# A change to a kernel

A Trainium2 kernel in raw Bass. Each change is traced through the code before it is run; then its result is given, and at the end why.

## The kernel

This version passes the check below.

~~~python
from contextlib import ExitStack
from itertools import combinations
import concourse.bass as bass
from concourse import mybir
F32 = mybir.dt.float32
F16 = mybir.dt.float16
I16 = mybir.dt.int16
F32R = mybir.dt.float32r
I32 = mybir.dt.int32
ALU = mybir.AluOpType
ACT = mybir.ActivationFunctionType
P = 128
QUAD = 32
PER_GRAM = P // QUAD
N_PAIRED = 10
N_SINGLE = 2
N_LONG = 1
WARM_UP = 72
TABLE_RING = 3
TABLE_K = 8
HALF = 4
QUARTER = 2
HOT_RING = 5
SPLIT_RING = 3
LONG_K = 10
ACT_SINGLE = ((7,), (7,), (3, 7))
ACT_PAIR = ((7,), (3, 7))
IN_FLIGHT = 2
ONE_HOT_ROWS = 2048
SIDE = 2
RUNS_A_GROUP = 2
FIRST_RUNS = 2
KEEP_WARM = 8
def pair_slots(feat):
    cols = feat - 1
    tiles = 3
    extra = cols - 2 * tiles * PER_GRAM
    short = [extra + 1 + tiles * (PER_GRAM - 1 - r) for r in range(PER_GRAM)]
    long = [cols + 1 - tiles * (PER_GRAM - r) for r in range(PER_GRAM)]
    free_row = [min(long[r] + tiles - 1, QUAD - 1 - (short[r] + tiles - 1)) for r in range(PER_GRAM)]
    free_row[-1] = QUAD - (short[-1] + tiles - 1)
    extra_row = free_row[-1] - extra
    assert extra >= 0 and cols < QUAD
    for r in range(PER_GRAM):
        assert free_row[r] >= long[r] + tiles - 1 and free_row[r] + short[r] + tiles - 1 <= QUAD - (r < PER_GRAM - 1)
    assert extra_row >= long[-1] + extra - 1
    return tiles, extra, short, long, free_row, extra_row
def plan_tables(vocab):
    least = min(vocab)
    assert least % TABLE_K == 0 and least * LONG_K // TABLE_K < ONE_HOT_ROWS
    small = [f for f in range(len(vocab)) if vocab[f] == least]
    longer = [f for f in range(len(vocab)) if vocab[f] * TABLE_K == least * LONG_K]
    def runs_without(one_hot):
        runs = []
        for f in range(len(vocab)):
            if f in one_hot:
                continue
            if runs and runs[-1][-1] == f - 1 and len(runs[-1]) < 4:
                runs[-1].append(f)
            else:
                runs.append([f])
        return runs
    choices = [(fs, long) for fs in combinations(small, N_SINGLE + N_PAIRED) for long in combinations(longer, N_LONG)]
    one_hot, long = min(choices, key=lambda c: len(runs_without(c[0] + c[1])))
    return one_hot[:N_SINGLE] + long + one_hot[N_SINGLE:], runs_without(one_hot + long)
def dlrm_tower_kernel(nc, bottom_t, ids, ids_t, tables, w1_ab, w1_tiles, w2, b2, w3, out):
    B, FEAT = ids.shape
    D = bottom_t.shape[0]
    N1, N2 = w2.shape
    CHUNKS = B // P
    COLS = FEAT - 1
    TILES, EXTRA, SHORT, LONG, FREE_ROW, EXTRA_ROW = pair_slots(FEAT)
    STAGE = EXTRA + TILES
    GROUPS = P // PER_GRAM
    BANKS = 4
    BANK = 512
    K1 = N1 // P
    loaded, without = plan_tables([t.shape[0] for t in tables])
    N_ALL = len(loaded)
    ALONE = N_SINGLE + N_LONG
    groups = [(n,) for n in range(ALONE)] + [(n, n + 1) for n in range(ALONE, N_ALL, 2)]
    FULL = len(groups)
    TP = tables[loaded[0]].shape[0] // TABLE_K
    TP16 = TP // 16 * 16
    blocks = [tables[loaded[of[0]]].shape[0] // TP for of in groups]
    quarters = [blocks[g] // QUARTER for g in range(FULL)]
    halves = [-(-blocks[g] // HALF) for g in range(FULL)]
    QUARTERS_BY = [sum(quarters[:g + 1]) for g in range(FULL)]
    HALVES_BY = [sum(halves[:g + 1]) for g in range(FULL)]
    half_quarters = [QUARTERS_BY[g] - quarters[g] + min((h + 1) * HALF // QUARTER, quarters[g])
                     for g in range(FULL) for h in range(halves[g])]
    act_blocks = [ACT_SINGLE[g] if g < ALONE else ACT_PAIR[(g - ALONE) % 2] for g in range(FULL)]
    ACT_HOT_BY = [sum(map(len, act_blocks[:g + 1])) for g in range(FULL)]
    DVE_HOT_BY = [sum(blocks[:g + 1]) - ACT_HOT_BY[g] for g in range(FULL)]
    PAIRS_BY = [sum(len(of) > 1 for of in groups[:g + 1]) for g in range(FULL)]
    LAST = CHUNKS - 1
    sizes = [[16, 16]] * CHUNKS
    gram_units = []
    for c in range(CHUNKS):
        for u, n in enumerate(sizes[c]):
            gram_units.append((c, sum(sizes[c][:u]), n, len(gram_units) % BANKS))
    UNITS_BY = [sum(len(sizes[b]) for b in range(c + 1)) for c in range(CHUNKS)]
    runs = [list(without) for c in range(CHUNKS)]
    end_run = runs[LAST].pop()
    runs[LAST] += [end_run[:-1], end_run[-1:]]
    RUNS = [len(runs[c]) for c in range(CHUNKS)]
    LATE_RUNS = [2 * (c == LAST) for c in range(CHUNKS)]
    early = [(c, i) for c in range(2) for i in range(RUNS[c])]
    early_in = [min(FIRST_RUNS + j // RUNS_A_GROUP, FULL - 1) for j in range(len(early))]
    assert RUNS[0] % 2 == 0 and sum(g == FULL - 1 for g in early_in) <= RUNS_A_GROUP
    slot = {f: i for i, f in enumerate(f for run in runs[0] for f in run)}
    pt_order = [(c, i) for c in range(CHUNKS) for i in range(RUNS[c])]
    with ExitStack() as ctx:
        def sb(name, shape, dt=F32):
            return ctx.enter_context(nc.sbuf_tensor(name, shape, dt))
        def ps(name, shape):
            return ctx.enter_context(nc.psum_tensor(name, shape, F32))
        def sem(name):
            return ctx.enter_context(nc.semaphore(name))
        ids_sb = sb("ids_sb", [P, CHUNKS * FEAT], I32)
        ids_b = sb("ids_b", [P, TABLE_RING, 2, B], I16)
        row_i = sb("row_i", [P, TABLE_K + LONG_K], I32)
        row_f = sb("row_f", [P, TABLE_K + LONG_K])
        tbl = sb("tbl", [P, TABLE_RING, 2 * TABLE_K, D])
        high = sb("high", [P, SPLIT_RING, 2, HALF, D], F32R)
        low = sb("low", [P, SPLIT_RING, 2, HALF, D], F32R)
        hot = sb("hot", [P, HOT_RING, QUARTER, 2, B], F32R)
        rows = sb("rows", [P, 2, len(slot), D])
        ET = sb("ET", [P, CHUNKS, P // SIDE, QUAD, SIDE])
        Z = sb("Z", [P, 2, 2 * STAGE, P])
        W1Z = sb("W1Z", [P, TILES, N1])
        W1A_B = sb("W1A_B", [P, 2, N1])
        W2S = sb("W2S", [P, K1, N2])
        W3S = sb("W3S", [P, N2])
        b2_sb = sb("b2_sb", [P, N2])
        ident = sb("ident", [P, P])
        ones = sb("ones", [1, P])
        warm = sb("warm", [P, P], F16)
        botT = sb("botT", [P, CHUNKS, P])
        H1T = sb("H1T", [P, K1, P])
        H2 = sb("H2", [P, N2])
        y = sb("y", [P, CHUNKS])
        pT = [ps(f"pT{i}", [P, BANK]) for i in range(2)]
        pG = ps("pG", [P, BANKS * BANK])
        pH = ps("pH", [P, K1 * P])
        pF = ps("pF", [P, N2])
        spare_use = (LAST, RUNS[LAST] - 2)
        pH_last = pT[pt_order.index(spare_use) % 2]
        pF_last = pT[1 - pt_order.index(spare_use) % 2][:, 0:N2]
        ids_in = sem("ids_in")
        tbl_in = [sem(f"tbl_in_{n}") for n in range(N_ALL)]
        ids_b_in = [sem(f"ids_b_in_{n}") for n in range(N_ALL)]
        tbl_half_in = sem("tbl_half_in")
        bot_in = sem("bot_in")
        w1ab_in = sem("w1ab_in")
        weights_in = sem("weights_in")
        w1z_in = sem("w1z_in")
        rows_in = [[sem(f"rows_in_{c}_{i}") for i in range(RUNS[c])] for c in range(CHUNKS)]
        ident_zero = sem("ident_zero")
        ident_done = sem("ident_done")
        row_i_done = sem("row_i_done")
        row_f_done = sem("row_f_done")
        high_done = sem("high_done")
        low_done = sem("low_done")
        hot_done = sem("hot_done")
        away_done = sem("away_done")
        hot_act_done = sem("hot_act_done")
        quarters_used = sem("quarters_used")
        first_looked_up = sem("first_looked_up")
        end_moved = sem("end_moved")
        lookup_moved = sem("lookup_moved")
        pads_done = sem("pads_done")
        w1ab_done = sem("w1ab_done")
        transposed = sem("transposed")
        et_act = sem("et_act")
        et_dve = sem("et_dve")
        grams = sem("grams")
        z_act = sem("z_act")
        z_dve = sem("z_dve")
        packed = [sem(f"packed_{c}") for c in range(CHUNKS)]
        packed_pool = sem("packed_pool")
        packed_act = sem("packed_act")
        warm_done = sem("warm_done")
        dense1 = sem("dense1")
        z_zeroed = sem("z_zeroed")
        ones_done = sem("ones_done")
        h1_done = sem("h1_done")
        dense2 = sem("dense2")
        h2_done = sem("h2_done")
        y_done = sem("y_done")
        out_done = sem("out_done")
        block = ctx.enter_context(nc.Block())
        def mover(i):
            return (et_dve, et_act)[i % 2]
        def moved_until(c, i):
            return sum(len(range(i % 2, RUNS[b], 2)) for b in range(c)) + i // 2 + 1
        def transposed_until(c, i):
            return sum(RUNS[:c]) + i + 1
        def units_of(c):
            return range(UNITS_BY[c] - len(sizes[c]), UNITS_BY[c])
        def unit_before(k):
            return k - BANKS if k >= BANKS else None
        def lookup_bank(g, m):
            at = (g % 2 * 2 + m) * BANK
            return pG[:, at:at + B]
        def table_blocks(g, ks):
            count = len(groups[g])
            if count == 1:
                return tbl[0:TP, g % TABLE_RING, ks, :]
            return tbl[0:TP, g % TABLE_RING, :, :].rearrange("p (m k) d -> p m k d", m=count)[:, :, ks, :]
        def half_blocks(part, g, h):
            count, slot_of = len(groups[g]), (HALVES_BY[g] - halves[g] + h) % SPLIT_RING
            n = min(HALF, blocks[g] - h * HALF)
            return part[0:TP, slot_of, 0, 0:n, :] if count == 1 else part[0:TP, slot_of, 0:count, 0:n, :]
        def hot_block(g, k):
            q = (QUARTERS_BY[g] - quarters[g] + k // QUARTER) % HOT_RING
            return hot[0:TP, q, k % QUARTER, 0:len(groups[g]), :]
        def row_number(g, k):
            return row_f[0:TP, TABLE_K * (blocks[g] > TABLE_K) + k:TABLE_K * (blocks[g] > TABLE_K) + k + 1]
        def wait_half_free(eng, g, h):
            before = HALVES_BY[g] - halves[g] + h - SPLIT_RING
            if before >= 0:
                eng.wait_ge(quarters_used, half_quarters[before])
        def wait_hot_free(eng, g, k):
            before = QUARTERS_BY[g] - quarters[g] + k // QUARTER - HOT_RING
            if before >= 0:
                eng.wait_ge(quarters_used, before + 1)
        def pack(eng, c, r):
            n = SHORT[r] + TILES - 1
            return eng.dma_start(Z[QUAD * r + FREE_ROW[r]:QUAD * r + FREE_ROW[r] + n, c % 2, STAGE + EXTRA:2 * STAGE, :],
                                 Z[QUAD * r:QUAD * r + n, c % 2, EXTRA:STAGE, :])
        def pack_extra(eng, c):
            at = P - QUAD
            return eng.dma_start(Z[at + EXTRA_ROW:at + EXTRA_ROW + EXTRA, c % 2, STAGE + EXTRA:STAGE + 2 * EXTRA, :],
                                 Z[at:at + EXTRA, c % 2, 0:EXTRA, :])
        @block.sync
        def _(sp):
            sp.dma_start(ids_sb[:, :], ids.rearrange("(p c) f -> p (c f)", c=CHUNKS)).then_inc(ids_in, 16)
            for g, members in enumerate(groups):
                if g >= TABLE_RING:
                    sp.wait_ge(hot_done, DVE_HOT_BY[g - TABLE_RING])
                    sp.wait_ge(away_done, ACT_HOT_BY[g - TABLE_RING])
                    sp.wait_ge(low_done, HALVES_BY[g - TABLE_RING])
                for m, n in enumerate(members):
                    f = loaded[n]
                    sp.dma_start(ids_b[:, g % TABLE_RING, m, :], ids_t[f:f + 1, :].to_broadcast([P, B])
                                 ).then_inc(ids_b_in[n], 16)
                for m, n in enumerate(members):
                    if g < TABLE_RING and n >= IN_FLIGHT:
                        sp.wait_ge(tbl_in[n - IN_FLIGHT], 32)
                    t = tables[loaded[n]].rearrange("(p k) d -> p k d", k=blocks[g])
                    for ks in ((slice(0, HALF), slice(HALF, TABLE_K)) if n == 0 else (slice(0, blocks[g]),)):
                        landed = tbl_half_in if ks.stop < TABLE_K else tbl_in[n]
                        to = slice(m * TABLE_K + ks.start, m * TABLE_K + ks.stop)
                        sp.dma_start(tbl[0:TP16, g % TABLE_RING, to, :], t[0:TP16, ks, :]).then_inc(landed, 16)
                        sp.dma_start(tbl[TP16:TP, g % TABLE_RING, to, :], t[TP16:TP, ks, :]).then_inc(landed, 16)
            sp.dma_start(W1A_B[:, :, :], w1_ab).then_inc(w1ab_in, 16)
            sp.dma_start(botT[:, :, :], bottom_t.rearrange("d (c p) -> d c p", c=CHUNKS)).then_inc(bot_in, 16)
            sp.dma_start(W1Z[:, :, :], w1_tiles).then_inc(w1z_in, 16)
            sp.dma_start(b2_sb[:, :], b2.rearrange("(a n) -> a n", a=1).to_broadcast([P, N2])).then_inc(weights_in, 16)
            sp.dma_start(W2S[:, :, :], w2.rearrange("(k p) n -> p k n", p=P)).then_inc(weights_in, 16)
            sp.dma_start(W3S[:, :], w3.rearrange("n a -> a n").to_broadcast([P, N2])).then_inc(weights_in, 16)
            for c in range(CHUNKS):
                sp.wait_ge(z_dve, UNITS_BY[c])
                sp.wait_ge(z_act, UNITS_BY[c])
                for r in range(PER_GRAM if 0 < c < LAST else PER_GRAM // 2):
                    pack(sp, c, r).then_inc(packed[c], 16)
                if 0 < c < LAST:
                    pack_extra(sp, c).then_inc(packed[c], 16)
                if c == 0:
                    pack(sp, c, PER_GRAM // 2).then_inc(packed[c], 16)
            sp.wait_ge(y_done, CHUNKS)
            sp.dma_start(out.rearrange("(p c) a -> p (c a)", c=CHUNKS), y[:, :]).then_inc(out_done, 16)
            sp.wait_ge(out_done, 16)
        @block.gpsimd
        def _(pool):
            pool.wait_ge(ident_zero, 1)
            pool.affine_select(out=ident[:, :], in_=ident[:, :], compare_op=ALU.not_equal, fill=1.0,
                               base=0, pattern=[[-1, P]], channel_multiplier=1).then_inc(ident_done, 1)
            pool.iota(row_i[:, 0:TABLE_K], pattern=[[1, TABLE_K]], base=0, channel_multiplier=TABLE_K).then_inc(row_i_done, 1)
            pool.iota(row_i[:, TABLE_K:], pattern=[[1, LONG_K]], base=0, channel_multiplier=LONG_K).then_inc(row_i_done, 1)
            pool.wait_ge(ids_in, 16)
            for c in range(CHUNKS):
                for i, run in enumerate(runs[c]):
                    if c >= 2:
                        pool.wait_ge(transposed, transposed_until(c - 2, max(
                            j for j, before in enumerate(runs[c - 2]) if set(before) & set(run))))
                    for f in run:
                        pool.indirect_dma_start(
                            out=rows[:, c % 2, slot[f], :], out_offset=None, in_=tables[f][:, :],
                            in_offset=bass.IndirectOffsetOnAxis(ap=ids_sb[:, c * FEAT + f:c * FEAT + f + 1], axis=0),
                        ).then_inc(rows_in[c][i], 16)
            pool.wait_ge(z_dve, UNITS_BY[LAST])
            pool.wait_ge(z_act, UNITS_BY[LAST])
            pack(pool, LAST, PER_GRAM - 1).then_inc(packed_pool, 16)
        def move_run(engine_copy, eng, c, i):
            eng.wait_ge(transposed, transposed_until(c, i))
            f0, n = runs[c][i][0], len(runs[c][i])
            engine_copy(ET[:, c, :, f0:f0 + n, :].rearrange("d q f a -> d f q a"),
                        pT[pt_order.index((c, i)) % 2][:, 0:n * P].rearrange("d (f q a) -> d f q a", q=P // SIDE, a=SIDE)
                        ).then_inc(mover(i), 1)
        def move_gram(engine_copy, eng, k, half, moved):
            c, g0, count, bank = gram_units[k]
            eng.wait_ge(grams, k + 1)
            if c >= 2 and g0 == 0:
                eng.wait_ge(dense1, c - 1)
            at = g0 * PER_GRAM
            for s in (2 * half, 2 * half + 1):
                for r in range(PER_GRAM):
                    n = TILES + EXTRA * (r == PER_GRAM - 1)
                    by = LONG[r] - SHORT[r]
                    at_col = bank * BANK + SHORT[r] + TILES - n - 1
                    corner = pG[QUAD * s:QUAD * s + COLS, at_col:at_col + 1]
                    to = Z[QUAD * r:QUAD * r + COLS, c % 2, :, at:at + count * PER_GRAM
                           ].rearrange("m (g t) (j s a) -> m g t j s a", g=2, s=PER_GRAM, a=SIDE)
                    of = bass.AP(tensor=corner.tensor, offset=corner.offset,
                                 ap=[corner.ap[0], [by, 2], [1, n], [SIDE * QUAD, count // SIDE], [QUAD, SIDE]])
                    last = engine_copy(to[:, :, STAGE - n:STAGE, :, s, :], of)
            last.then_inc(moved, 1)
        @block.scalar
        def _(act):
            def make_high(g, h):
                wait_half_free(act, g, h)
                for n in groups[g]:
                    act.wait_ge(tbl_half_in if n == 0 and h == 0 else tbl_in[n], 32)
                ks = slice(h * HALF, min((h + 1) * HALF, blocks[g]))
                nc.scalar.copy(half_blocks(high, g, h), table_blocks(g, ks)).then_inc(high_done, 1)
            def one_hot_blocks(g, ks):
                for n in groups[g]:
                    act.wait_ge(ids_b_in[n], 16)
                if g == 0:
                    act.wait_ge(row_f_done, 1)
                for k in ks:
                    made = ACT_HOT_BY[g] - len(act_blocks[g]) + act_blocks[g].index(k)
                    wait_hot_free(act, g, k)
                    nc.scalar.activation(hot_block(g, k), ids_b[0:TP, g % TABLE_RING, 0:len(groups[g]), :], ACT.Abs, scale=-1.0,
                                         bias=row_number(g, k)).then_inc(away_done, 1)
                    act.wait_ge(away_done, made + 1)
                    nc.scalar.activation(hot_block(g, k), hot_block(g, k), ACT.Relu, scale=-1.0, bias=1.0).then_inc(hot_act_done, 1)
            def move_lookup(g):
                for m, n in enumerate(groups[g]):
                    if n == N_ALL - 1:
                        continue
                    if m + 1 < len(groups[g]):
                        act.wait_ge(first_looked_up, PAIRS_BY[g])
                    else:
                        act.wait_ge(quarters_used, QUARTERS_BY[g])
                    nc.scalar.copy(ET[:, :, :, loaded[n], :].rearrange("d c q a -> d (c q) a"),
                                   lookup_bank(g, m).rearrange("d (q a) -> d q a", a=SIDE)).then_inc(lookup_moved, 1)
            def zero_pads():
                nc.scalar.memzero(ET[:, :, :, FEAT:QUAD, :].rearrange("d c q f a -> d (c q) (f a)")).then_inc(pads_done, 1)
            zero_pads()
            make_high(0, 0)
            make_high(0, 1)
            one_hot_blocks(0, act_blocks[0])
            for g in range(FULL):
                if g + 1 < FULL:
                    make_high(g + 1, 0)
                if g:
                    move_lookup(g - 1)
                if g + 1 < FULL:
                    one_hot_blocks(g + 1, [k for k in act_blocks[g + 1] if k < HALF])
                    for h in range(1, halves[g + 1]):
                        make_high(g + 1, h)
                    one_hot_blocks(g + 1, [k for k in act_blocks[g + 1] if k >= HALF])
                for j, (c, i) in enumerate(early):
                    if i % 2 == 1 and early_in[j] == g:
                        move_run(nc.scalar.copy, act, c, i)
            move_lookup(FULL - 1)
            def relu_h1(c):
                act.wait_ge(dense1, c + 1)
                half = K1 // 2
                for k in (0, half):
                    src = pH[:, k * P:(k + half) * P]
                    if c == LAST and k == half:
                        act.wait_ge(dense1, c + 2)
                        src = pH_last[:, 0:half * P]
                    nc.scalar.activation(H1T[:, k:k + half, :].rearrange("n k p -> n (k p)"),
                                         src, ACT.Relu).then_inc(h1_done, 1)
            def runs_of(c, first, end):
                for i in range(first, end):
                    if i % 2 == 1:
                        move_run(nc.scalar.copy, act, c, i)
            act.wait_ge(z_zeroed, 1)
            act.wait_ge(ones_done, 1)
            first, second = units_of(0)
            move_gram(nc.scalar.copy, act, first, 1, z_act)
            move_gram(nc.scalar.copy, act, second, 1, z_act)
            act.wait_ge(z_dve, UNITS_BY[0])
            act.wait_ge(z_act, UNITS_BY[0])
            pack(nc.scalar, 0, PER_GRAM - 1).then_inc(packed[0], 16)
            pack_extra(nc.scalar, 0).then_inc(packed[0], 16)
            first, second = units_of(1)
            move_gram(nc.scalar.copy, act, first, 1, z_act)
            move_gram(nc.scalar.copy, act, second, 1, z_act)
            move_run(nc.scalar.copy, act, 2, 1)
            relu_h1(0)
            runs_of(2, 2, RUNS[2])
            first, second = units_of(2)
            move_gram(nc.scalar.copy, act, first, 1, z_act)
            relu_h1(1)
            move_gram(nc.scalar.copy, act, second, 1, z_act)
            runs_of(3, 0, RUNS[3])
            for k in units_of(LAST):
                move_gram(nc.scalar.copy, act, k, 1, z_act)
            act.wait_ge(z_dve, UNITS_BY[LAST])
            act.wait_ge(z_act, UNITS_BY[LAST])
            pack(nc.scalar, LAST, PER_GRAM // 2).then_inc(packed_act, 16)
            pack_extra(nc.scalar, LAST).then_inc(packed_act, 16)
            relu_h1(LAST)
        @block.vector
        def _(dve):
            nc.vector.memset(ident[:, :], 0.0).then_inc(ident_zero, 1)
            nc.vector.memset(warm[:, :], 0.0).then_inc(warm_done, 1)
            nc.vector.memset(Z[:, :, :, :], 0.0).then_inc(z_zeroed, 1)
            dve.wait_ge(row_i_done, 2)
            nc.vector.tensor_copy(row_f[:, :], row_i[:, :]).then_inc(row_f_done, 1)
            dve.wait_ge(z_zeroed, 1)
            nc.vector.memset(Z[0:QUAD, :, 2 * STAGE - 1, :], 1.0).then_inc(ones_done, 1)
            nc.vector.memset(ones[:, :], 1.0).then_inc(ones_done, 1)
            dve.wait_ge(row_f_done, 1)
            def prepare(g):
                for n in groups[g]:
                    dve.wait_ge(ids_b_in[n], 16)
                for k in range(blocks[g]):
                    if k not in act_blocks[g]:
                        wait_hot_free(dve, g, k)
                        nc.vector.tensor_scalar(hot_block(g, k), ids_b[0:TP, g % TABLE_RING, 0:len(groups[g]), :],
                                                row_number(g, k), None, ALU.is_equal).then_inc(hot_done, 1)
                    if k % HALF == 1:
                        h = k // HALF
                        ks = slice(h * HALF, min((h + 1) * HALF, blocks[g]))
                        wait_half_free(dve, g, h)
                        dve.wait_ge(high_done, HALVES_BY[g] - halves[g] + h + 1)
                        nc.vector.tensor_tensor(half_blocks(low, g, h), table_blocks(g, ks), half_blocks(high, g, h),
                                                ALU.subtract).then_inc(low_done, 1)
            for g in range(FULL):
                prepare(g)
                for j, (c, i) in enumerate(early):
                    if i % 2 == 0 and early_in[j] == g - 1:
                        move_run(nc.vector.tensor_copy, dve, c, i)
            dve.wait_ge(w1ab_in, 16)
            nc.vector.tensor_tensor(W1A_B[:, 0, :], W1A_B[:, 0, :], W1A_B[:, 1, :], ALU.add).then_inc(w1ab_done, 1)
            for j, (c, i) in enumerate(early):
                if i % 2 == 0 and early_in[j] == FULL - 1:
                    move_run(nc.vector.tensor_copy, dve, c, i)
            dve.wait_ge(quarters_used, QUARTERS_BY[FULL - 1])
            for cs in (slice(0, 1), slice(1, CHUNKS)):
                nc.vector.tensor_copy(ET[:, cs, :, loaded[-1], :].rearrange("d c q a -> d (c q) a"),
                                      lookup_bank(FULL - 1, 1)[:, cs.start * P:cs.stop * P].rearrange("d (q a) -> d q a", a=SIDE)
                                      ).then_inc(end_moved, 1)
            def dense3(c):
                dve.wait_ge(dense2, c + 1)
                if c == 0:
                    dve.wait_ge(weights_in, 3 * 16)
                if c:
                    dve.wait_ge(y_done, c)
                h2 = pF_last
                if c < LAST:
                    nc.vector.tensor_tensor(H2[:, :], pF[:, :], b2_sb[:, :], ALU.add).then_inc(h2_done, 1)
                    dve.wait_ge(h2_done, c + 1)
                    h2 = H2
                nc.vector.scalar_tensor_tensor(out=H2[:, :], in0=h2[:, :], scalar=0.0, in1=W3S[:, :],
                                               op0=ALU.max, op1=ALU.mult, accum_out=y[:, c:c + 1]).then_inc(y_done, 1)
            def runs_of(c, first, end):
                for i in range(first, end):
                    if i % 2 == 0:
                        move_run(nc.vector.tensor_copy, dve, c, i)
            first, second = units_of(0)
            move_gram(nc.vector.tensor_copy, dve, first, 0, z_dve)
            move_gram(nc.vector.tensor_copy, dve, second, 0, z_dve)
            first, second = units_of(1)
            move_gram(nc.vector.tensor_copy, dve, first, 0, z_dve)
            move_run(nc.vector.tensor_copy, dve, 2, 0)
            move_gram(nc.vector.tensor_copy, dve, second, 0, z_dve)
            runs_of(2, 1, RUNS[2])
            dense3(0)
            first, second = units_of(2)
            move_gram(nc.vector.tensor_copy, dve, first, 0, z_dve)
            move_run(nc.vector.tensor_copy, dve, 3, 0)
            move_gram(nc.vector.tensor_copy, dve, second, 0, z_dve)
            runs_of(3, 1, RUNS[3] - LATE_RUNS[3])
            dense3(1)
            runs_of(3, RUNS[3] - LATE_RUNS[3], RUNS[3])
            for k in units_of(LAST):
                move_gram(nc.vector.tensor_copy, dve, k, 0, z_dve)
            dve.wait_ge(dense1, LAST)
            for k in (0, K1 // 2):
                nc.vector.tensor_scalar(H1T[:, k:k + K1 // 2, :].rearrange("n k p -> n (k p)"), pH[:, k * P:(k + K1 // 2) * P],
                                        0.0, None, ALU.max).then_inc(h1_done, 1)
            dense3(LAST - 1)
            dense3(LAST)
        @block.tensor
        def _(pe):
            def free_pt(use):
                k = pt_order.index(use)
                if k >= 2:
                    before = pt_order[k - 2]
                    pe.wait_ge(mover(before[1]), moved_until(*before))
                return pT[k % 2]
            def transpose_run(c, i):
                pe.wait_ge(rows_in[c][i], 16 * len(runs[c][i]))
                bank = free_pt((c, i))
                for x, f in enumerate(runs[c][i]):
                    last = nc.tensor.transpose(bank[:, x * P:(x + 1) * P], rows[:, c % 2, slot[f], :], ident[:, :])
                last.then_inc(transposed, 1)
            def dense_layer2(c):
                if c == 0:
                    pe.wait_ge(weights_in, 3 * 16)
                if 0 < c < LAST:
                    pe.wait_ge(h2_done, c)
                for k in range(K1):
                    if k % (K1 // 2) == 0:
                        pe.wait_ge(h1_done, 2 * c + k // (K1 // 2) + 1)
                    last = nc.tensor.matmul((pF if c < LAST else pF_last)[:, :], H1T[:, k, :], W2S[:, k, :],
                                            start=k == 0 and c < LAST, stop=k == K1 - 1)
                last.then_inc(dense2, 1)
            pe.wait_ge(warm_done, 1)
            for x in range(WARM_UP):
                nc.tensor.matmul(pF[:, 0:P], warm[:, :], warm[:, :], start=True, stop=True)
            def look_up(g):
                if g >= 2:
                    pe.wait_ge(lookup_moved, groups[g - 2][-1] + 1)
                members = range(len(groups[g]))
                def products(part, m, ks):
                    for k in ks:
                        h = k // HALF
                        if part is high:
                            if k % HALF == 0 and m == 0:
                                pe.wait_ge(high_done, HALVES_BY[g] - halves[g] + h + 1)
                            if m == 0 and k in act_blocks[g]:
                                pe.wait_ge(hot_act_done, ACT_HOT_BY[g] - len(act_blocks[g]) + act_blocks[g].index(k) + 1)
                            elif m == 0:
                                pe.wait_ge(hot_done, DVE_HOT_BY[g] - sum(j >= k and j not in act_blocks[g] for j in range(blocks[g])) + 1)
                        elif k % HALF == 0 and m == 0:
                            pe.wait_ge(low_done, HALVES_BY[g] - halves[g] + h + 1)
                        weights = half_blocks(part, g, h)
                        done = nc.tensor.matmul(lookup_bank(g, m), weights[:, m, k % HALF, :] if len(members) > 1 else weights[:, k % HALF, :],
                                                hot_block(g, k)[:, m, :], start=part is high and k == 0,
                                                stop=part is low and k == blocks[g] - 1)
                    return done
                for first in range(0, blocks[g] - QUARTER, QUARTER):
                    ks = range(first, first + QUARTER)
                    for m in members:
                        products(high, m, ks)
                    for m in members:
                        done = products(low, m, ks)
                    done.then_inc(quarters_used, 1)
                    if g == FULL - 1 and first == QUARTER:
                        transpose_early(g)
                ks = range(blocks[g] - QUARTER, blocks[g])
                for m in members:
                    products(high, m, ks)
                    done = products(low, m, ks)
                    done.then_inc(quarters_used if m == members[-1] else first_looked_up, 1)
            def transpose_early(g):
                for j, (c, i) in enumerate(early):
                    if early_in[j] == g:
                        transpose_run(c, i)
            pe.wait_ge(ident_done, 1)
            for g in range(FULL):
                look_up(g)
                if g < FULL - 1:
                    transpose_early(g)
            def dense_layer1(c, weights, acts, units=range(K1), first=False, last=False):
                for k in units:
                    bank, at, clears = pH, k, k == 0
                    if c == LAST and k >= K1 // 2:
                        bank, at, clears = pH_last, k - K1 // 2, k == K1 // 2
                    done = nc.tensor.matmul(bank[:, at * P:(at + 1) * P], weights[:, k * P:(k + 1) * P], acts,
                                            start=first and clears, stop=last, skip_group_check=True)
                return done
            def dense_layer1_bottom(c, units=range(K1)):
                if c:
                    pe.wait_ge(h1_done, 2 * c)
                else:
                    pe.wait_ge(bot_in, 16)
                    pe.wait_ge(w1ab_done, 1)
                if c == LAST and K1 - 1 in units:
                    pe.wait_ge(mover(spare_use[1]), moved_until(*spare_use))
                dense_layer1(c, W1A_B[:, 0, :], botT[:, c, :], units, first=True)
            def wait_banks(k):
                if unit_before(k) is not None:
                    pe.wait_ge(z_dve, unit_before(k) + 1)
                    pe.wait_ge(z_act, unit_before(k) + 1)
            def keep_warm(k):
                wait_banks(k)
                at = gram_units[k][3] * BANK
                for x in range(KEEP_WARM):
                    nc.tensor.matmul(pG[:, at:at + P], warm[:, :], warm[:, :], start=True, stop=True)
            def gram_unit(k):
                c, g0, count, bank = gram_units[k]
                wait_banks(k)
                for j in range(count):
                    q0 = (g0 + j) // SIDE * PER_GRAM
                    four = ET[:, c, q0:q0 + PER_GRAM, :, (g0 + j) % SIDE]
                    at = bank * BANK + j * QUAD
                    for s in range(PER_GRAM):
                        last = nc.tensor.matmul(pG[QUAD * s:QUAD * s + COLS, at:at + COLS], four[:, s, 0:COLS], four[:, s, 1:FEAT],
                                                start=True, stop=True, tile_position=(0, QUAD * s))
                last.then_inc(grams, 1)
            def pair_tile(c, t, units=range(K1)):
                return dense_layer1(c, W1Z[:, t, :], Z[:, c % 2, STAGE + EXTRA + t, :], units, last=t == TILES - 1)
            def wait_packed(c):
                if c < LAST:
                    pe.wait_ge(packed[c], 16 * (PER_GRAM + 1))
                else:
                    pe.wait_ge(packed[c], 16 * (PER_GRAM // 2))
                    pe.wait_ge(packed_act, 2 * 16)
                    pe.wait_ge(packed_pool, 16)
            def wait_runs(c):
                for i in range(RUNS[c] - 2, RUNS[c]):
                    pe.wait_ge(mover(i), moved_until(c, i))
            def pairs(c, tiles=range(TILES)):
                for t in tiles:
                    done = pair_tile(c, t)
                if TILES - 1 in tiles:
                    done.then_inc(dense1, 1)
            def stay_busy():
                for x in range(KEEP_WARM):
                    nc.tensor.matmul(pF[:, 0:P], warm[:, :], warm[:, :], start=True, stop=True)
            pe.wait_ge(pads_done, 1)
            pe.wait_ge(lookup_moved, N_ALL - 1)
            pe.wait_ge(end_moved, 1)
            wait_runs(0)
            first, second = units_of(0)
            gram_unit(first)
            dense_layer1_bottom(0)
            gram_unit(second)
            pe.wait_ge(end_moved, 2)
            wait_runs(1)
            first, second = units_of(1)
            gram_unit(first)
            transpose_run(2, 0)
            gram_unit(second)
            transpose_run(2, 1)
            stay_busy()
            pe.wait_ge(ones_done, 1)
            pe.wait_ge(w1z_in, 16)
            wait_packed(0)
            pairs(0)
            transpose_run(2, 2)
            transpose_run(2, 3)
            dense_layer2(0)
            dense_layer1_bottom(1)
            for i in range(4, RUNS[2]):
                transpose_run(2, i)
            first, second = units_of(2)
            keep_warm(first)
            wait_runs(2)
            gram_unit(first)
            wait_packed(1)
            pairs(1)
            transpose_run(3, 0)
            gram_unit(second)
            transpose_run(3, 1)
            dense_layer2(1)
            dense_layer1_bottom(2)
            for i in range(2, RUNS[3]):
                transpose_run(3, i)
            first, second = units_of(3)
            keep_warm(first)
            wait_runs(3)
            gram_unit(first)
            wait_packed(2)
            pairs(2, [0])
            gram_unit(second)
            pairs(2, range(1, TILES))
            pe.wait_ge(ones_done, 2)
            nc.tensor.matmul(pF_last[:, :], ones[0:1, :], b2_sb[0:1, :], start=True, stop=False)
            dense_layer1_bottom(3)
            dense_layer2(2)
            wait_packed(3)
            for units in (range(K1 // 2), range(K1 // 2, K1)):
                for t in range(TILES):
                    done = pair_tile(3, t, units)
                done.then_inc(dense1, 1)
            dense_layer2(3)
def kernel(**inputs):
    import numpy as np
    import concourse.bacc as bacc
    from concourse.bass_utils import run_bass_kernel_spmd
    n_tables = sum(name.startswith("tbl_") for name in inputs)
    tables = [np.ascontiguousarray(inputs[f"tbl_{i}"]) for i in range(n_tables)]
    bottom = np.asarray(inputs["r_bottom_mlp_out"])
    ids = np.ascontiguousarray(inputs["ids"])
    w1 = np.asarray(inputs["W_top1"])
    w2 = np.ascontiguousarray(inputs["W_top2"])
    n_ids, feat = ids.shape
    d, n1 = bottom.shape[1], w1.shape[1]
    chunks = n_ids // P
    pair_rows = feat * (feat - 1) // 2
    tiles, extra, short, long, free_row, extra_row = pair_slots(feat)
    w1_tiles = np.zeros((P, tiles, n1), w1.dtype)
    def put(f, row, t):
        at = d + f * (f - 1) // 2
        w1_tiles[row:row + f, t] = w1[at:at + f]
    for r in range(PER_GRAM):
        for t in range(tiles):
            put(long[r] + t, QUAD * r, t)
            put(short[r] + t, QUAD * r + free_row[r], t)
    for t in range(extra):
        put(t + 1, P - QUAD + extra_row, t)
    w1_tiles[QUAD - 1, tiles - 1] = np.asarray(inputs["b_top1"])
    w1_ab = np.ascontiguousarray(np.stack([w1[0:d], w1[d + pair_rows:d + pair_rows + d]], axis=1))
    def by_chunk(a):
        return np.ascontiguousarray(a.reshape(P, chunks, -1).transpose(2, 1, 0).reshape(-1, n_ids))
    nc = bacc.Bacc("TRN2", target_bir_lowering=False, num_devices=1)
    arrays = {}
    def given(name, a):
        arrays[f"in_{name}"] = a
        return nc.dram_tensor(f"in_{name}", a.shape, mybir.dt.from_np(a.dtype), kind="ExternalInput").ap()
    out = nc.dram_tensor("out_y", (n_ids, 1), F32, kind="ExternalOutput").ap()
    dlrm_tower_kernel(nc, given("bottom_t", by_chunk(bottom)), given("ids", ids), given("ids_t", by_chunk(ids).view(np.int16)[:, ::2].copy()),
                      [given(f"tbl_{i}", t) for i, t in enumerate(tables)],
                      given("w1_ab", w1_ab), given("w1_tiles", w1_tiles), given("W_top2", w2),
                      given("b_top2", np.ascontiguousarray(inputs["b_top2"])),
                      given("W_top3", np.ascontiguousarray(inputs["W_top3"])), out)
    r = run_bass_kernel_spmd(nc, [arrays], core_ids=[0])
    return r.results[0]["out_y"]
~~~

## The check

Each version is built for the chip and then run in the instruction-level simulator with its race detector on. The run must end, and the outputs must be finite and agree with the reference within bounds. A version can fail by a data race, a semaphore race, a deadlock, NaN or inf, wrong values, a read of memory that it has not written, or a refusal by the build. The simulator fills memory that was never written with NaN and refuses most reads of bytes that still belong to an earlier tile.

## Change 1, to the kernel above

~~~diff
--- before.py
+++ after.py
@@ -28,6 +28,7 @@
 IN_FLIGHT = 2
 ONE_HOT_ROWS = 2048
 SIDE = 2
+TOGETHER = 2
 RUNS_A_GROUP = 2
 FIRST_RUNS = 2
 KEEP_WARM = 8
@@ -98,7 +99,7 @@
     gram_units = []
     for c in range(CHUNKS):
         for u, n in enumerate(sizes[c]):
-            gram_units.append((c, sum(sizes[c][:u]), n, len(gram_units) % BANKS))
+            gram_units.append((c, sum(sizes[c][:u]), n, u * 2))
     UNITS_BY = [sum(len(sizes[b]) for b in range(c + 1)) for c in range(CHUNKS)]
     runs = [list(without) for c in range(CHUNKS)]
     end_run = runs[LAST].pop()
@@ -199,7 +200,7 @@
         def units_of(c):
             return range(UNITS_BY[c] - len(sizes[c]), UNITS_BY[c])
         def unit_before(k):
-            return k - BANKS if k >= BANKS else None
+            return k - 2 if k >= 2 else None
         def lookup_bank(g, m):
             at = (g % 2 * 2 + m) * BANK
             return pG[:, at:at + B]
@@ -309,12 +310,12 @@
                 for r in range(PER_GRAM):
                     n = TILES + EXTRA * (r == PER_GRAM - 1)
                     by = LONG[r] - SHORT[r]
-                    at_col = bank * BANK + SHORT[r] + TILES - n - 1
+                    at_col = bank * BANK + COLS * (s % TOGETHER) + SHORT[r] + TILES - n - 1
                     corner = pG[QUAD * s:QUAD * s + COLS, at_col:at_col + 1]
                     to = Z[QUAD * r:QUAD * r + COLS, c % 2, :, at:at + count * PER_GRAM
                            ].rearrange("m (g t) (j s a) -> m g t j s a", g=2, s=PER_GRAM, a=SIDE)
                     of = bass.AP(tensor=corner.tensor, offset=corner.offset,
-                                 ap=[corner.ap[0], [by, 2], [1, n], [SIDE * QUAD, count // SIDE], [QUAD, SIDE]])
+                                 ap=[corner.ap[0], [by, 2], [1, n], [SIDE * QUAD * TOGETHER, count // SIDE], [QUAD * TOGETHER, SIDE]])
                     last = engine_copy(to[:, :, STAGE - n:STAGE, :, s, :], of)
             last.then_inc(moved, 1)
         @block.scalar
@@ -594,9 +595,12 @@
                 for j in range(count):
                     q0 = (g0 + j) // SIDE * PER_GRAM
                     four = ET[:, c, q0:q0 + PER_GRAM, :, (g0 + j) % SIDE]
-                    at = bank * BANK + j * QUAD
-                    for s in range(PER_GRAM):
-                        last = nc.tensor.matmul(pG[QUAD * s:QUAD * s + COLS, at:at + COLS], four[:, s, 0:COLS], four[:, s, 1:FEAT],
+                    at = bank * BANK + j * QUAD * TOGETHER
+                    rows_out = QUAD * (TOGETHER - 1) + COLS
+                    for s in range(0, PER_GRAM, TOGETHER):
+                        some = four[:, s:s + TOGETHER]
+                        last = nc.tensor.matmul(pG[QUAD * s:QUAD * s + rows_out, at:at + TOGETHER * COLS],
+                                                some.rearrange("d s f -> d (s f)")[:, 0:rows_out], some[:, :, 1:FEAT],
                                                 start=True, stop=True, tile_position=(0, QUAD * s))
                 last.then_inc(grams, 1)
             def pair_tile(c, t, units=range(K1)):
~~~

### Trace

1. Hunks in order.
 - `TOGETHER = 2`: a new module constant.
 - `gram_units` bank: `len(gram_units) % BANKS` becomes `u * 2`, so the first unit of a chunk starts at pG bank 0 and the second at bank 2.
 - `unit_before`: `k - BANKS` becomes `k - 2`, which changes the z_dve and z_act values in `wait_banks`.
 - `move_gram`: the source column gains `COLS * (s % TOGETHER)` and the gram strides double to 128 and 64 columns.
 - `gram_unit`: one matmul now covers two samples, writing `rows_out` = 32 + COLS partitions by 2·COLS columns at a pitch of 64 columns. It reads ET.

2. Shapes. The inputs are not printed. `pair_slots` admits FEAT = 27, COLS = 26, EXTRA = 2, and these serve as an example. `units_of(3)` is the last chunk, so CHUNKS = 4 and B = 512. Each unit has 16 grams.

3. Does the PSUM footprint fit? A unit takes 16·64 = 1024 columns, which is two banks.
 - j = 0 covers columns 0..51, and j = 7 covers 448..499, inside the first bank.
 - j = 8 starts at 512, column 0 of the second bank. j = 15 ends at 960 + 52 = 1012.
 - No matmul straddles a bank, so the one-bank rule holds. Unit 0 owns banks 0 and 1; unit 1 owns banks 2 and 3.

4. Is the stationary operand legal and written? `four` has strides 64 (sample pair group) and 2 (feature), and 32·2 = 64, so "d (s f)" merges. Columns 0..57 take features 0..31 of the first sample and 0..25 of the next. Features 27..31 are pads, zeroed by `zero_pads`, and PE has `pe.wait_ge(pads_done, 1)`. The column tile starts at partition 0 or 64, matching `tile_position=(0, QUAD * s)` for s = 0 and 2.

5. Is the moving operand acceptable? `some[:, :, 1:FEAT]` is [128, 2, 26] and the output is [58, 52]. Element counts agree, 2·26 = 52. Whether the builder demands equal rank is not visible in the printed lines, so no refusal is derived from it.

6. Do the movers pick the right blocks? Sample s is on rows 32·s onward and, inside its pair, columns COLS·(s % 2) onward; these are the diagonal blocks.
 - For r = 3, n = 5: SHORT = 3 gives start 0, and the long run reaches 21..25, the last column of the block.
 - For s odd, 26 is added, reaching 51, inside the 52 written.
 - The 16 grams step by 64: `[128, 8]`, `[64, 2]`. This agrees with the matmul pitch.
 - The copy crosses a bank, which the Trainium skill allows: one instruction may read several PSUM banks on this chip. DVE takes partitions 0–63 and ACT 64–127, so their quadrants differ.

7. Is reuse between gram units ordered? Unit 2 (banks 0, 1) waits z_dve and z_act ≥ 1, unit 0 moved. Unit 3 waits ≥ 2, unit 4 ≥ 3, unit 7 ≥ 6. Each covers the previous holder of the same banks. `keep_warm(4)` and `keep_warm(6)` call `wait_banks` first too.

8. Can the tighter waits deadlock? Unit 4 needs unit 2 moved; DVE moves unit 2 right after unit 1, and ACT after its chunk-0 packs, neither needing unit 4. Unit 6 needs unit 4 moved, gated in `move_gram` by dense1 ≥ 1, which `pairs(0)` posts earlier on PE. Unit 7 needs unit 5, gated by nothing issued after unit 7. No cycle appears.

9. Who held the banks before the first gram units? Lookups use `at = (g % 2 * 2 + m) * BANK`. FULL = 3 + 10/2 = 8, so the last group g = 7 uses bank 2 for m = 0 and bank 3 for m = 1. Bank 2 and earlier lookups are moved by ACT, covered by `pe.wait_ge(lookup_moved, N_ALL - 1)`. Bank 3 is evacuated by DVE in two copies:
 `for cs in (slice(0, 1), slice(1, CHUNKS))` reading `lookup_bank(FULL - 1, 1)` columns 0..127, then 128..511, each adding 1 to end_moved.

10. Does unit 1 wait for the second copy? PE order is:
 `pe.wait_ge(end_moved, 1)`, `wait_runs(0)`, `gram_unit(first)`, `dense_layer1_bottom(0)`, `gram_unit(second)`, `pe.wait_ge(end_moved, 2)`.
 Before the change unit 1 was in bank 1, and bank 3 was first touched by unit 3, after the wait for 2. Now unit 1 writes banks 2 and 3 before that wait. `unit_before(1)` is None, so `wait_banks` adds nothing.

11. Could another wait imply the second copy?
 - `wait_runs(0)` waits chunk-0 early runs; DVE issues all early `move_run` calls before the end copies.
 - `dense_layer1_bottom(0)` waits bot_in and `w1ab_done` ≥ 1, from a DVE add also before them.
 - No semaphore PE has waited on is incremented by DVE at or after its second copy.

 Nothing orders them.

12. Do the bytes overlap? Unit 1 with j = 10 starts at bank 3 column 128, and j = 15 ends at 500, on all quadrants. The second copy reads columns 128..511 on all partitions. These are the same words, TensorE write against VectorE read. The Trainium skill also states that accesses by two engines to one bank and quadrant must be guarded, whatever the columns; j = 8 and 9 violate that too.

13. Does timing rescue it? Between the wait for 1 and unit 1, PE issues 32 gram matmuls and K1 dense ones, so the second copy may well finish first and values may come out right. That is a duration, not an ordering. A race detector concerned with ordering would still flag it.

14. Weighing: layout, strides, pads, reuse and progress hold. The one fault is the unordered pair on pG bank 3, unit 1's matmuls against DVE's second end copy, present on every run as a missing edge. The expected first failure is a data race in PSUM; a lesser doubt is the rank of the moving operand at build time.

Verdict before the run: it fails with a data race (chance of passing: 7 in 100).

### Result

The version failed with a data race.

~~~text
PsumBankConflict: PSUM bank conflict (core 0): PE WRITE(pG) and the earlier DVE READ(pG) both use PSUM bank 5, partitions 0-31, and nothing orders them: the earlier instruction is DVE instruction #87 and engine PE is only synchronized with DVE instructions through #86.
Prior Instruction I-796 : DVE TensorCopy out=[dt.float32@ET_set+4148:[[16384, 128], [64, 192], [1, 2]]] in=[dt.float32@pG_set+1664:[[2048, 128], [1, 384]]]  update:S[end_moved]++1
Current Instruction I-1409 :  PE Matmult out=[dt.float32@pG_set+1536:[[2048, 58], [1, 52]]] in=[dt.float32@ET_set+3074:[[16384, 128], [64, 2], [2, 26]], dt.float32@ET_set+3072:[[16384, 128], [2, 58]]] start_tensor_calc=True stop_tensor_calc=True tile_size=(128, 64) tile_position=(0, 0) 
~~~

## Trying a fix

Steps 10 to 12 already found this fault. The message's PE write at pG_set+1536 is unit 1's matmul j = 8; the earlier DVE read at pG_set+1664, I-796, is the second end copy. The repair must put `pe.wait_ge(end_moved, 2)` ahead of unit 1.

~~~diff
--- before.py
+++ after.py
@@ -631,6 +631,6 @@
             gram_unit(first)
             dense_layer1_bottom(0)
+            pe.wait_ge(end_moved, 2)
             gram_unit(second)
-            pe.wait_ge(end_moved, 2)
             wait_runs(1)
             first, second = units_of(1)
~~~

Unit 1 now starts only after both end copies have read pG. DVE needs only `quarters_used` at its final count for them, which PE posts in the last lookup, so no cycle arises. Bank 2 stays covered by `lookup_moved`, and later units wait on z_dve and z_act. The remaining risk is a fault hidden behind this first stop, in the paired layout or its strided moves; the trace's arithmetic for both holds on a recount, so a pass is likely. Chance of passing: 90 in 100.

The patched version passed the check.

The run confirms that nothing else stopped this version; no chip ran it. The patch cures the fault and keeps the change. It gives up overlap between the second copy and unit 1's j = 0 to 7, which use bank 2; a wait before j = 8 would keep it. "DVE needs only `quarters_used`" is false: `w1ab_in` and the early runs' `transposed` come first. No cycle follows, since no wait separates the two end copies.

## Why change 1 failed

The rule in the message decides the case: a TensorE write and a VectorE access to one bank and quadrant need an order between them, whichever columns they touch. The Trainium skill's PSUM page agrees: guard by bank × quadrant.

Before the change unit 1 used bank 1, and the first gram unit in bank 3 was unit 3, after the wait for 2. A chip is exposed: the skill measured such overlaps as error 1004 with wrong reads. Whether the two overlap in time there was not run.

The trace in hindsight. The verdict before the run was right. Step 10 decided it by placing unit 1 in banks 2 and 3 ahead of the wait for 2, and that holds. Step 11 is right that nothing orders the two, but its sentence that no semaphore PE has waited on is incremented by DVE at or after the second copy is false as written: that copy increments `end_moved`, on which PE has waited. That wait is for 1, which the first copy alone meets, so it does not count the second copy's increment.

Step 12 stressed the shared words from j = 10 but also named j = 8 and 9; the message reports j = 8, disjoint columns of one bank. Step 2's example COLS = 26 is confirmed by the printed 52 and 58.

The builder doubt in step 5 is settled: the printed matmul has a moving operand with two free dimensions and ran as far as the checker, and the patched version keeps it. That version's pass also fits steps 7 and 8 on reuse and progress.

To carry over. When a change renumbers or widens the PSUM banks that a unit writes, list the previous holder of every bank and quadrant it now covers. Where another engine made that holder's last access, find what orders the first write there after it, even where the columns are disjoint.
